# A change to a kernel

A Trainium2 kernel in raw Bass. Each change is traced through the code before it is run; then its result is given, and at the end why.

## The inputs

From the reference program:

~~~python
kernel_name = 'mk_flamingo_gated_d1_seqx_r4_0a0707'
~~~

The reference program's inputs, by name, type and shape:

~~~text
x: float32 [4, 1024, 256]
ctx_768: float32 [4, 154, 192]
mask_BxS2_bk0: bool [4, 154]
g_xattn: float32 [1]
g_ffn: float32 [1]
L0_xattn_W_q: float32 [256, 512]
L0_xattn_W_k: float32 [192, 512]
L0_xattn_W_v: float32 [192, 512]
L0_xattn_W_o: float32 [512, 256]
L0_xattn_b_o: float32 [256]
L0_ffn_gate_w: float32 [32, 256]
L0_ffn_e_bias: float32 [32]
L0_ffn_up_w: float32 [32, 128, 256]
L0_ffn_down_w: float32 [32, 256, 128]
L0_ffn_shared_up_w: float32 [512, 256]
L0_ffn_shared_down_w: float32 [256, 512]
~~~

## The kernel

This version passes the check below. Parts that the changes do not touch are left out, as marked.

~~~python
from contextlib import ExitStack
import concourse.bass as bass
from concourse import mybir
F32 = mybir.dt.float32
BF16 = mybir.dt.bfloat16
I32 = mybir.dt.int32
U32 = mybir.dt.uint32
U8 = mybir.dt.uint8
ALU = mybir.AluOpType
ACT = mybir.ActivationFunctionType
AX_X = mybir.AxisListType.X
P = 128
# ... lines 13 to 17 left out
N_TOK, D = 4096, 256
NB, J = 4, 154
NH, DH, INNER = 8, 64, 512
KC, MC = D // P, INNER // P
NE, NG, GE, TOPG, TOPK = 32, 8, 4, 4, 6
NT = N_TOK // P
TB = 4
# ... lines 25 to 31 stand in the diff
REGION = N_TOK + P
# ... lines 33 to 50 stand in the diff
AHEAD, STORE_LAG = 8, 15
R_ID, R_W, R_TO, R_BASE, ROW = D, D + TOPK, D + 2 * TOPK, D + 3 * TOPK, D + 3 * TOPK + 2
GAP, FULL = 5, 3
DVE_NORM = tuple(t for t in range(10, NT) if t % 4 in (2, 3))
ACT_NORM = tuple(t for t in range(10, NT) if t % 4 in (0, 1))
ROW_0 = DUMMY - TOPK * N_TOK
EARLY, EARLY_PAIRS, XT_EARLY = 10, 14, 16
SEG_END = (EARLY, EARLY, 12, 16, 20, 24, 28, 30, 31, NT)
NSEG = len(SEG_END)
NTAB = -(-NSEG // 4)
# ... lines 61 to 69 left out
LATE = [(i, s) for i in range(FULL, NBLK) for s in range(8) if i >= GAP or s >= 4][:-2 * TB]
SHARED_STEP = {10 + 11 * k // 3: task for k, task in enumerate(LATE)}
LAST = NBLK - 1
def flamingo_block(nc, x, x_t, ctx_t, mask, g_xattn, g_ffn, w_q, w_k, w_v, w_o, b_o, gate_t, e_bias,
# ... lines 74 to 76 left out
    rows = nc.dram_tensor("routed_rows", [DUMMY + NE * P + P, ROW], F32, kind="Internal").ap()
    parts = nc.dram_tensor("token_parts", [TOPK * N_TOK + N_TILES * P, D], F32, kind="Internal").ap()
    part_tiles = parts[0:TOPK * N_TOK, :].rearrange("(t p k) d -> t p (k d)", p=P, k=TOPK)
    with ExitStack() as ctx:
        def sb(name, shape, dt):
            return ctx.enter_context(nc.sbuf_tensor(name, shape, dt))
        def sem(name):
            return ctx.enter_context(nc.semaphore(name))
        ps = ctx.enter_context(nc.psum_tensor("ps", [P, 8, 512], F32))
        x_all = sb("x_all", [P, NT, D], F32)
        big = sb("big", [P, TAIL + 4 * TB * P + TB * ROW + 432], F32)
        xt_in = big[:, 0:V_AT].rearrange("p (t c n) -> p t c n", t=NT, c=KC)
        v_all = [big[:, V_AT + b * V_SIZE:V_AT + (b + 1) * V_SIZE] for b in range(NB)]
        k_all = big[:, K_AT:PROB_AT].rearrange("p (m n) -> p m n", m=MC)
        att_t = big[:, ATT_AT:ATT_AT + INNER]
        w_exp = big[:, 0:TAIL].rearrange("p (e n) -> p e n", e=NE)
        w_shared = sb("w_shared", [P, 2048], F32)
        up_sh = w_shared[:, 0:1024].rearrange("p (c s n) -> p c s n", c=KC, s=4)
        down_sh = w_shared[:, 1024:2048].rearrange("p (s n) -> p s n", s=4)
        gate_w = sb("gate_w", [P, KC, NE], F32)
# ... lines 97 to 102 left out
        bias_o = sb("bias_o", [P, D], F32)
# ... lines 104 to 106 left out
        ones_bf = sb("ones_bf", [P, P], BF16)
# ... lines 108 to 113 left out
        mask_bf = sb("mask_bf", [P, NB, J], BF16)
        mv2 = sb("mv2", [P, 2 * TB, 2], F32)
        rstd2 = sb("rstd2", [P, TB], F32)
        x_n1 = sb("x_n1", [P, 2, D], F32)
        x1t = sb("x1t", [P, KC, P], F32)
        mean_w = x1t[:, 1, :]
        q_t = [big[:, Q_AT:ATT_AT].rearrange("p (m n) -> p m n", m=MC),
               x_n1[:, :, :].rearrange("p a d -> p (a d)").rearrange("p (m n) -> p m n", m=MC)]
# ... lines 122 to 132 left out
        att = sb("att", [P, 3 * NCH * P], F32)
        prob = [att[:, 0:NCH * P], att[:, NCH * P:2 * NCH * P], big[:, PROB_AT:Q_AT]]
        x_n2c = att[:, 0:TB * ROW].rearrange("p (t d) -> p t d", t=TB)
        prob_t = att[:, 2 * NCH * P:3 * NCH * P]
# ... lines 137 to 139 left out
        x2t = [a.rearrange("p (c n) -> p c n", c=KC) for a in (
            hid_0[:, 0:1024], hid_0[:, 1024:2048], mid[:, 0:1024], mid[:, 1024:2048], mid[:, 2048:3072],
            mid[:, 12 * ROW:12 * ROW + 1024], mid[:, 12 * ROW + 1024:12 * ROW + 2048], att[:, 2816:3840])]
        sums = big[:, 0:N_LAST * TOPK * D].rearrange("p (r k d) -> p r k d", r=N_LAST, k=TOPK)
        parts_sb = [a.rearrange("p (k d) -> p k d", k=TOPK) for a in (
            big[:, TAIL:TAIL + TOPK * D], big[:, TAIL + TOPK * D:TAIL + 2 * TOPK * D],
            x_n2[:, :, :].rearrange("p t d -> p (t d)")[:, 0:TOPK * D])]
# ... lines 147 to 150 left out
        score, biased, key = [routing[:, i * P:(i + 1) * P].rearrange("p (t e) -> p t e", t=TB) for i in (1, 2, 3)]
# ... lines 152 to 162 left out
        y_sb = [hid_0[:, i * 512:(i + 1) * 512] for i in range(4)] + [
            hot[:, :, :, :].rearrange("p t k e -> p (t k e)")[:, 256:768],
            picked[:, :, :, :].rearrange("p t k e -> p (t k e)")[:, 0:512],
            x_n2[:, :, :].rearrange("p t d -> p (t d)")[:, TOPK * D:TOPK * D + 512],
            big[:, TAIL + 2 * TOPK * D:TAIL + 2 * TOPK * D + 512]]
        mask_u8 = picked[:, :, :, :].rearrange("p t k e -> p (t k e)")[:, 0:NB * J // 4].bitcast(U8)
# ... lines 169 to 196 left out
        wk, wv, wq, wo = [flat[:, i * 1024:(i + 1) * 1024].rearrange("p (c n) -> p c n", c=n)
                          for i, n in enumerate((2, 2, KC, MC))]
        ctx_w = mid[:, 0:2 * NB * WIN].rearrange("p (c b w) -> p c b w", c=2, b=NB)
# ... lines 200 to 214 left out
        s_ready = sem("constants_ready")
        s_tanh = sem("tanh_ready")
        s_mask = sem("mask_row_ready")
        s_wos = sem("output_weights_scaled")
        s_xb = sem("output_bias_added")
        s_mp = sem("map_psum")
        s_ma = sem("map_saved_by_act")
# ... lines 222 to 227 stand in the diff
        s_max = sem("max_ready")
        s_exp = sem("exp_ready")
        s_rs = sem("sum_inverted")
        s_pn = sem("prob_ready")
        s_pnv = sem("prob_ready_by_dve")
        s_pna = sem("prob_ready_by_act")
        s_ptp = sem("prob_t_first_and_rest_psum")
        s_pt = sem("prob_t")
        s_at = sem("heads_out_t")
        s_av = sem("attn_out_psum")
        s_x1 = sem("residual_ready")
# ... lines 239 to 276 left out
        s_pp = sem("parts_psum")
        s_fin = sem("tile_finished")
        s_st = sem("output_stored")
        norm_sets = [x_n2[:, 0:TB, :], x_n2[:, TB:2 * TB, :], x_n2b, x_n2c]
        def normed_blk(b):
            return norm_sets[b % 3 if b < NBLK - 1 else 3]
# ... lines 283 to 289 stand in the diff
            return 4 if i < LAST else s
        def ring_row(p):
            return ring[:, p % AHEAD, :, :] if p % AHEAD < 6 else ring_end[:, p % AHEAD - 6, :, :]
        def xt(p):
            return xt_early[p % 2] if p < XT_EARLY else xt_late[:, p % 2, :]
        block = ctx.enter_context(nc.Block())
        def map_groups():
            for b in range(0, NB, 2):
                for m in range(MC):
# ... lines 299 to 304 left out
            return (g + 2) // 2 if eng == 0 else (g + 1) // 2
        @block.sync
        def _(sp):
            def load_x(i):
                sp.dma_start(x_all[:, 8 * i:8 * i + 8, :], x_tiles[:, 8 * i:8 * i + 8, :]).then_inc(s_x[i], 16)
            def load_x_t(i):
# ... lines 311 to 317 stand in the diff
            sp.dma_start(wv, w_v).then_inc(s_wv, 16)
            load_ctx(2)
            sp.dma_start(wq, w_q).then_inc(s_wq, 16)
            load_x(0)
            load_x_t(0)
            sp.dma_start(wo, w_o).then_inc(s_wo, 16)
# ... lines 324 to 326 left out
            sp.wait_ge(s_ready, 1)
            sp.dma_start(rows[DUMMY:DUMMY + NE * P, :].rearrange("(t p) d -> p t d", p=P),
                         pad_row[:].unsqueeze(1).broadcast_to([P, NE, ROW])).then_inc(s_zf, 16)
            sp.dma_start(w_shared[:], w_sh).then_inc(s_sh, 16)
            for i in range(2):
                sp.wait_ge(s_hq, NT // 2 * (i + 1))
                sp.dma_start(w_exp[:, 8 * i:8 * i + 8, :], w_moe[:, 8 * i:8 * i + 8, :]).then_inc(s_we[i], 16)
            sp.wait_ge(s_av, NT)
            sp.dma_start(w_exp[:, 16:NE, :], w_moe[:, 16:NE, :]).then_inc(s_we[2], 16)
            sp.wait_ge(s_end, 1)
            regs = [[sp.alloc_register(f"sp_row_{i}_{j}") for j in range(4)] for i in range(4)]
            def pad_ends(q):
                sp.load(regs[q % 4], end_i[0:1, 4 * q:4 * q + 4])
                for j in range(4):
                    at = sp.snap(regs[q % 4][j], min_val=0, max_val=DUMMY)
                    sp.dma_start(rows[bass.ds(at, P), :], pad_row[:]).then_inc(s_zf, 16)
            for q in range(5):
                pad_ends(q)
            for i in range(3):
                sp.wait_ge(s_sca[i], 16 * 24)
            sp.wait_ge(s_row, 1)
            sp.wait_ge(s_up, 4 * 4)
            def load_rows(p):
                if p % 2 == 0:
                    sp.load(regs[p // 2 % 4], row_i[0:1, 2 * p:2 * p + 4])
                if p >= AHEAD:
                    sp.wait_ge(s_rt, p - AHEAD + 1)
                    sp.wait_ge(s_pick, (p - AHEAD) // 2 + 1)
                for j in range(2):
                    at = sp.snap(regs[p // 2 % 4][p % 2 * 2 + j], min_val=0, max_val=DUMMY + NE * P)
                    sp.dma_start(ring_row(p)[:, j, :], rows[bass.ds(at, P), :]).then_inc(s_ld[p % AHEAD], 16)
            def store(t):
                sp.wait_ge(s_fin, t + 1)
                sp.dma_start(out_tiles[t], x_all[:, t, :]).then_inc(s_st, 16)
            for p in range(N_PAIRS):
                if p == 2048 // (2 * ROW):
                    pad_ends(6)
                    sp.wait_ge(s_up, 4 * 5)
# ... lines 365 to 368 left out
                if p == EARLY_PAIRS:
                    for i in range(3):
                        sp.wait_ge(s_sca[i], 16 * 24 * len(range(i, NBLK, 3)))
                    sp.wait_ge(s_zf, 16 * (NE + 1))
# ... lines 373 to 375 left out
            sp.wait_ge(s_ed, N_PAIRS)
            for i in range(N_LAST):
# ... lines 378 to 381 left out
                if t in SEG_END:
                    done = DONE[SEG_END.index(t) + 1] if t < SEG_END[-2] else N_PAIRS
                    for j in range(8):
                        sp.wait_ge(s_ys[j], 32 * -(-(done - j) // 8))
                sp.dma_start(sums[:, i, :, :].rearrange("p k d -> p (k d)"), part_tiles[NT - N_LAST + i]).then_inc(s_pl2[i], 16)
            sp.wait_ge(s_st, 16 * NT)
        @block.gpsimd
# ... lines 389 to 396 stand in the diff
            for r in range(3):
                nc.gpsimd.memset(norm_sets[r][:, :, R_BASE:ROW], 0.0)
            nc.gpsimd.memset(run[:], 0.0)
            nc.gpsimd.memset(group_2[:, :, NG:12], -BIG)
            nc.gpsimd.memset(masked[:, :, NE:NE + 2], -BIG)
            nc.gpsimd.memset(mean_w, 1.0 / D).then_inc(s_clr, 1)
# ... lines 403 to 408 left out
            def normalise(T):
                pool.wait_ge(s_rs, T + 1)
                p3 = prob[T % 3].rearrange("p (h j) -> p h j", h=NH)[:, :, 0:J]
                nc.gpsimd.tensor_tensor(p3, p3, rsum[:, T % 2, :].unsqueeze(2).broadcast_to([P, NH, J]),
                                        ALU.mult).then_inc(s_pn, 1)
            def scatter(i):
# ... lines 415 to 417 left out
                nc.gpsimd.indirect_dma_start(
                    rows, bass.IndirectOffsetOnAxis(ap=slots[:, t, k:k + 1], axis=0), normed(t), None
                ).then_inc(s_sca[t // TB % 3], 16)
            def slot_step(T, k):
                if k == 0:
                    pool.wait_ge(s_hq, T + 2)
                elif k == 1 and T < NT:
                    pool.wait_ge(s_sc, T + 1)
                elif k == 2:
                    pool.wait_ge(s_ptp, 2 * T - 3)
                elif k == 3:
                    pool.wait_ge(s_av, T - 2)
                elif k == 4:
                    pool.wait_ge(s_ptp, 2 * T - 2)
                elif k == 5:
                    pool.wait_ge(s_pt, 3 * T - 3)
# ... lines 434 to 448 left out
            pool.wait_ge(s_rk, NBLK - 1)
# ... lines 450 to 463 left out
            pool.wait_ge(s_x2p, NBLK)
            two_rows(first + 18)
            pool.wait_ge(s_lg, NBLK)
            two_rows(first + 20)
            pool.wait_ge(s_lt, NBLK)
# ... lines 469 to 475 left out
            pool.wait_ge(s_rk, NBLK)
# ... lines 477 to 500 left out
            for p in range(N_PAIRS):
# ... lines 502 to 505 left out
                for j in range(2):
                    nc.gpsimd.indirect_dma_start(
                        parts, bass.IndirectOffsetOnAxis(ap=place[:, p // 2 % 8, p % 2 * 2 + j:p % 2 * 2 + j + 1], axis=0),
                        y_sb[p % 8][:, j * D:(j + 1) * D], None,
                        bounds_check=bound, oob_is_err=False).then_inc(s_ys[p % 8], 16)
        @block.scalar
        def _(act):
            A = nc.scalar
            act.dma_start(gates[:, 0:1], g_xattn.partition_broadcast(P)).then_inc(s_const, 16)
            act.dma_start(gates[:, 1:2], g_ffn.partition_broadcast(P)).then_inc(s_const, 16)
            act.dma_start(cst[:], consts).then_inc(s_const, 16)
            act.dma_start(bias_o[:], b_o.partition_broadcast(P)).then_inc(s_const, 16)
            act.dma_start(bias_e[:], e_bias.partition_broadcast(P)).then_inc(s_const, 16)
            act.dma_start(gate_w[:], gate_t).then_inc(s_const, 16)
# ... lines 520 to 526 stand in the diff
                bank = RING_BANKS[g % 7]
                act.wait_ge(s_mp, g + 1)
                if g == FIRST_Q + 3:
                    save_q(0)
                if g == 6:
                    act.wait_ge(s_const, 16 * 6)
                    A.activation(tanh_g[:], gates[:], ACT.Tanh).then_inc(s_tanh, 1)
                    act.drain()
                if g == 12:
                    act.wait_ge(s_wo, 16)
                    A.activation(wo, wo, ACT.Copy, scale=tanh_g[:, 0:1]).then_inc(s_wos, 1)
                if kind == "k":
# ... lines 539 to 545 stand in the diff
                if q == 0 and T >= 3:
                    act.wait_ge(s_ptp, 2 * T - 4)
                for i in range(BANK_H[q]):
                    h = BANK_0[q] + i
                    ins = A.activation(prob[T % 3][:, h * JP:h * JP + J], ps[:, q, i * J:(i + 1) * J], ACT.Exp,
                                       bias=nmax[:, T % 2, h:h + 1], scale=rstd1[:, T:T + 1], accum_out=esum[:, T % 2, h:h + 1])
                ins.then_inc(s_exp, 1)
            def normalise(T):
                act.wait_ge(s_rs, T + 1)
                for h in range(NH):
                    p1 = prob[T % 3][:, h * JP:h * JP + J]
                    ins = A.activation(p1, p1, ACT.Copy, scale=rsum[:, T % 2, h:h + 1])
                ins.then_inc(s_pna, 1)
            def save_prob_t(T, g):
                if g <= 1:
                    act.wait_ge(s_ptp, 2 * T + g + 1)
# ... lines 562 to 571 stand in the diff
                    act.wait_ge(s_dn, 2 * (i - 1))
                h = h_shared[i][:, s, :]
                A.activation(h, ps[:, s, :], ACT.Relu).then_inc(s_relu, 1)
                act.drain()
                A.activation(h, h, ACT.Square).then_inc(s_h, 1)
            def hidden_late(i, s):
                act.wait_ge(s_up, 4 * i + s + 1)
# ... lines 579 to 581 left out
                A.activation(h, ps[:, up_bank(i, s), :], ACT.Relu).then_inc(s_relu, 1)
                act.drain()
                A.activation(h, h, ACT.Square).then_inc(s_h, 1)
            def save_x2t(b, j):
                act.wait_ge(s_x2p, b + 1)
                if b == NBLK - 1:
                    act.wait_ge(s_av, NT)
                A.activation(x2t[b][:, :, 256 * j:256 * j + 256].rearrange("p c (t n) -> p c t n", t=2),
                             ps[:, x2t_bank(b, j), :].rearrange("p (t c n) -> p c t n", t=2, c=KC), ACT.Copy).then_inc(s_x2t, 1)
            def logits_exp(b):
# ... lines 592 to 594 left out
                A.activation(exp_t[:], ps[:, 5, 0:P], ACT.Exp, scale=-1.0).then_inc(s_le, 1)
            for T in range(NT + 3):
# ... lines 597 to 602 left out
                if T % 4 == 3 and T >= 7:
                    save_x2t((T - 7) // 4, 0)
                    save_x2t((T - 7) // 4, 1)
                    exps(T, 0)
                    save_prob_t(T - 2, 1)
                    save_prob_t(T - 2, 2)
                    exps(T, 1)
                    exps(T, 2)
# ... lines 611 to 621 stand in the diff
                    logits_exp((T - 7) // 4)
            act.wait_ge(s_av, NT)
            for i in range(2):
                for s in range(4):
                    hidden(i, s)
            save_x2t(7, 0)
            save_x2t(7, 1)
# ... lines 629 to 632 left out
            def save_rows_t(p):
# ... lines 634 to 638 left out
                A.activation(xt(p), ps[:, p % 2, :], ACT.Copy).then_inc(s_xts, 1)
            regs = [[act.alloc_register(f"act_exp_{i}_{j}") for j in range(4)] for i in range(2)]
            def copy_up(p):
# ... lines 642 to 647 left out
                for j in range(2):
                    e = act.snap(regs[p // 2 % 2][p % 2 * 2 + j], min_val=0, max_val=NE - 1)
                    ins = A.activation(w_up[p % 2][:, j, :], w_exp[:, bass.ds(e, 1), 0:256].rearrange("p a n -> p (a n)"), ACT.Copy)
                ins.then_inc(s_ewu, 1)
            def save_out(p):
# ... lines 653 to 658 left out
                for j in range(2):
                    ins = A.activation(y_sb[p % 8][:, j * D:(j + 1) * D], ps[:, 6, j * D:(j + 1) * D], ACT.Copy,
                                       scale=pair_w[:, p // 2 % 8, j, 0:1])
                ins.then_inc(s_ey[0], 1)
            def load_parts(t):
# ... lines 664 to 670 left out
                for k in range(0, TOPK, 2):
                    act.dma_start(parts_sb[t % 3][:, k:k + 2, :].rearrange("p k d -> p (k d)"),
                                  part_tiles[t][:, k * D:(k + 2) * D]).then_inc(s_pl[t % 3], 16)
# ... lines 674 to 692 left out
        def _(dve):
            V = nc.vector
            def newton(var, y, a, half, tmp):
                V.tensor_scalar(a, var, EPS, None, ALU.add)
                V.tensor_scalar(half, var, EPS, -0.5, ALU.add, ALU.mult)
# ... lines 698 to 702 left out
                for _ in range(3):
                    V.tensor_tensor(a, y, y, ALU.mult)
                    dve.drain()
                    V.tensor_tensor(a, a, half, ALU.mult)
# ... lines 707 to 709 left out
            def constants():
# ... lines 711 to 713 left out
                V.tensor_scalar(mask_bf[:].rearrange("p b j -> p (b j)"), mask_u8, -1.0, MASKED / DH, ALU.add, ALU.mult).then_inc(s_mask, 1)
# ... lines 715 to 726 left out
            def norm_in_scale(a, b):
                dve.drain()
                n = slice(a, b)
                newton(mv1[:, n, 1], rstd1[:, n], nwt[:, 0, n], nwt[:, 1, n], nwt[:, 2, n])
            for g, (kind, b, n) in enumerate(groups):
                if g % 2 == 0:
                    continue
                bank = RING_BANKS[g % 7]
                dve.wait_ge(s_mp, g + 1)
                if kind == "k":
# ... lines 737 to 743 stand in the diff
                    norm_in_scale(0, 4)
                if g == 7:
                    constants()
# ... lines 747 to 753 stand in the diff
                    norm_in_scale(4, 8)
            def maxima(T, q):
                if q == 0:
                    dve.wait_ge(s_sc, T + 1)
                h, n = BANK_0[q], BANK_H[q]
                V.tensor_reduce(nmax[:, T % 2, h:h + n], ps[:, q, 0:n * J].rearrange("p (a j) -> p a j", a=n),
# ... lines 760 to 766 left out
            def normalise(T):
                p3 = prob[T % 3].rearrange("p (h j) -> p h j", h=NH)[:, :, 0:J]
                V.tensor_tensor(p3, p3, rsum[:, T % 2, :].unsqueeze(2).broadcast_to([P, NH, J]), ALU.mult).then_inc(s_pnv, 1)
            def residual_add(T):
                dve.wait_ge(s_av, T + 1)
                dve.wait_ge(s_xb, T + 1)
                V.tensor_tensor(x_all[:, T, :], ps[:, 7, 0:D], x_all[:, T, :], ALU.add).then_inc(s_x1, 1)
# ... lines 774 to 778 left out
            def norm_out(b):
                mv, y = mv2[:, b % 2 * TB:(b % 2 + 1) * TB, :], rstd2[:]
                a, half, tmp = [nwt[:, i, 0:TB] for i in range(3)]
# ... lines 782 to 784 left out
                V.tensor_scalar(half, mv[:, :, 1], EPS, -0.5, ALU.add, ALU.mult)
# ... lines 786 to 802 left out
                V.tensor_tensor(a, a, half, ALU.mult)
# ... lines 804 to 811 left out
                for _ in range(2):
                    V.tensor_tensor(a, y, y, ALU.mult)
                    dve.drain()
                    V.tensor_tensor(a, a, half, ALU.mult)
# ... lines 816 to 818 left out
                if 3 <= b < NBLK - 1:
                    dve.wait_ge(s_x2p, b - 2)
                    dve.wait_ge(s_sca[b % 3], 16 * 24 * (b // 3))
                for i in range(TB):
                    T = TB * b + i
                    V.tensor_scalar(normed(T)[:, 0:D], x_all[:, T, :], mv[:, i, 0:1], rstd2[:, i:i + 1],
                                    ALU.subtract, ALU.mult).then_inc(s_xn2, 1)
# ... lines 826 to 829 left out
            def add_late(t):
                dve.wait_ge(s_dn2, t - TB * FULL + 1)
                V.scalar_tensor_tensor(x_all[:, t, :], ps[:, down_bank(t), t % 2 * D:(t % 2 + 1) * D], tanh_g[:, 1:2], x_all[:, t, :],
                                       ALU.mult, ALU.add).then_inc(s_acc2, 1)
            first, other, low, chosen = [grp[:, i, :, :] for i in range(4)]
# ... lines 835 to 841 left out
            def router_groups():
# ... lines 843 to 848 left out
                V.tensor_tensor(low, mn[:, :, 0:16:2], mn[:, :, 1:16:2], ALU.max)
                dve.drain()
                V.tensor_tensor(other, other, low, ALU.max)
# ... lines 852 to 880 left out
            def router_slots(b):
                dve.wait_ge(s_rk, b + 1)
                V.tensor_tensor(key[:], ps[:, 5, 0:P].rearrange("p (t e) -> p t e", t=TB),
# ... lines 884 to 888 left out
                V.tensor_tensor(key[:], key[:], sel[:], ALU.mult)
                V.tensor_tensor(live, live, run_d[:], ALU.add)
                dve.drain()
                for i in range(TB):
                    V.max(best[:, i, :], key[:, i, :])
# ... lines 894 to 896 left out
                if TB * b + 3 in SEG_END:
                    seg = SEG_END.index(TB * b + 3) + 1
                    V.tensor_tensor(run[:, seg * NE:(seg + 1) * NE], live, sel[:, 3, :], ALU.subtract)
                if TB * b + 2 in SEG_END:
                    seg = SEG_END.index(TB * b + 2) + 1
                    V.tensor_tensor(run[:, seg * NE:(seg + 1) * NE], live, run_h[:], ALU.subtract)
                    if TB * b + 2 == EARLY:
                        V.tensor_tensor(run[:, (seg + 1) * NE:(seg + 2) * NE], live, run_h[:], ALU.subtract)
                if TB * (b + 1) in SEG_END[:-1]:
                    seg = SEG_END.index(TB * (b + 1)) + 1
                    V.tensor_copy(run[:, seg * NE:(seg + 1) * NE], live)
                V.tensor_tensor(hot[:], key[:].unsqueeze(2).broadcast_to([P, TB, TOPK, NE]),
# ... lines 909 to 982 left out
            V.tensor_tensor(tiles_bf[:], tiles_c[:, 0, :, :], tiles_c[:, 1, :, :], ALU.subtract)
            V.tensor_tensor(tiles_f, tiles_c[:, 0, :, :], tiles_c[:, 1, :, :], ALU.subtract).then_inc(s_til, 1)
# ... lines 985 to 990 left out
            V.tensor_tensor(excl[:], cum[:], tiles_f[:, :, 0], ALU.subtract)
            V.tensor_tensor(skip[:], tiles_c[:, 0, :, 0], cum[:], ALU.subtract)
            dve.drain()
            for a, (_, n) in enumerate(TABLES):
# ... lines 995 to 998 left out
            for a, (_, n) in enumerate(TABLES):
# ... lines 1000 to 1008 left out
            def pick_rows(q):
# ... lines 1010 to 1013 left out
                at = 2 * q % AHEAD
                r = (ring[:, at:at + 2, :, :] if at < 6 else ring_end).rearrange("p a j d -> p (a j) d")
# ... lines 1016 to 1031 left out
            def save_out(p):
# ... lines 1033 to 1038 left out
                V.tensor_tensor(y_sb[p % 8].rearrange("p (j d) -> p j d", j=2),
                                ps[:, 7, :].rearrange("p (j d) -> p j d", j=2),
                                w.unsqueeze(2).broadcast_to([P, 2, D]), ALU.mult).then_inc(s_ey[1], 1)
            def add_parts(t, step):
# ... lines 1043 to 1046 left out
                elif step == 1:
# ... lines 1048 to 1085 left out
            for i in range(2, N_LAST):
# ... lines 1087 to 1090 left out
                dve.drain()
                V.tensor_tensor(x_all[:, t, :], x_all[:, t, :], g[:, 0, :], ALU.add)
                dve.drain()
                dve.wait_ge(s_pp, i - 1)
                V.tensor_tensor(x_all[:, t, :], ps[:, t % 4, 0:D], x_all[:, t, :], ALU.add).then_inc(s_fin, 1)
        @block.tensor
        def _(pe):
# ... lines 1098 to 1104 stand in the diff
                if T % 8 == 0:
                    pe.wait_ge(s_xt[T // 8], 16)
                if T >= 1:
                    pe.wait_ge(s_q, T)
                if T >= 9 and T % TB == 1:
# ... lines 1110 to 1117 stand in the diff
                if g >= 7:
                    pe.wait_ge((s_ma, s_mv)[(g - 7) % 2], saved((g - 7) % 2, g - 7))
                if kind == "k":
# ... lines 1121 to 1143 stand in the diff
                    queries(0).then_inc(s_hq, 1)
            queries(1).then_inc(s_hq, 1)
            pe.wait_ge(s_ma, saved(0, len(groups) - 1))
            pe.wait_ge(s_mv, saved(1, len(groups) - 1))
            pe.wait_ge(s_mask, 1)
            def bank_free(T, q):
                if T >= 1:
                    pe.wait_ge(s_exp, 3 * T - 2 + q)
            def mask_row(b, q):
                r = slice(0, DH) if q == 0 else slice(DH, 2 * DH)
                return M(ps[:, q, 0:BANK_H[q] * J].rearrange("p (h j) -> p h j", j=J), ones_bf[r, :],
                         mask_bf[r, b:b + 1, :].broadcast_to([DH, BANK_H[q], J]), start=True, stop=False,
                         skip_group_check=True)
            def head(T, m, half):
                b = T // (NT // NB)
                h = HALVES[m][half]
                q = 0 if h < BANK_0[1] else 1 if h < BANK_0[2] else 2
                r = slice(half * DH, (half + 1) * DH)
                at = (h - BANK_0[q]) * J
                return M(ps[:, q, at:at + J], q_t[T % 2][r, m, :], k_all[r, m, b * J:(b + 1) * J], start=False, stop=True,
                         skip_group_check=True)
            def scores(T):
                b = T // (NT // NB)
                pe.wait_ge(s_q, T + 1)
# ... lines 1168 to 1180 left out
            def probs_t(T, g):
                if g == 0:
                    if T in DVE_NORM:
                        pe.wait_ge(s_pnv, DVE_NORM.index(T) + 1)
                    elif T in ACT_NORM:
                        pe.wait_ge(s_pna, ACT_NORM.index(T) + 1)
                    else:
                        pe.wait_ge(s_pn, T + 1)
                    if T >= 1:
# ... lines 1190 to 1226 stand in the diff
                    T = TB * b + 2 * j + i
                    for c in range(KC):
                        ins = nc.tensor.transpose(ps[:, x2t_bank(b, j), i * 256 + c * P:i * 256 + (c + 1) * P],
                                                  normed(T)[:, c * P:(c + 1) * P], ident)
                if j == 1:
                    ins.then_inc(s_x2p, 1)
            def logits(b):
                pe.wait_ge(s_x2t, 2 * b + 2)
                for c in range(KC):
                    for i in range(TB):
                        ins = M(ps[i * NE:(i + 1) * NE, 5, 0:P], gate_w[:, c, :], x2t[b][:, c, i * P:(i + 1) * P],
                                start=c == 0, stop=c == KC - 1, skip_group_check=True)
# ... lines 1239 to 1242 left out
            def ranks(b):
# ... lines 1244 to 1247 left out
                M(o, tri_bf[:], sel[:], start=True, stop=False, skip_group_check=True)
                M(o, ones_bf[:], live.unsqueeze(1).broadcast_to([P, TB, NE]), start=False, stop=False, skip_group_check=True)
                for i in range(TB - 1):
                    ins = M(o[:, i + 1:TB, :], ones_bf[:], sel[:, i:i + 1, :].broadcast_to([P, TB - 1 - i, NE]),
                            start=False, stop=i == TB - 2, skip_group_check=True)
                ins.then_inc(s_rk, 1)
            def up(i, s):
# ... lines 1255 to 1257 left out
                if i == 0 and s == 3:
                    pe.wait_ge(s_pt, 3 * NT)
                if s == 0:
                    pe.wait_ge(s_x2t, 2 * i + 2)
                if i >= 1:
                    pe.wait_ge(s_relu, 4 * i + s - 3)
                for c in range(KC):
                    ins = M(ps[:, s, :], up_sh[:, c, s, :], x2t[i][:, c, :], start=c == 0, stop=c == KC - 1)
                ins.then_inc(s_up, 1)
            def down(i, h):
# ... lines 1268 to 1274 stand in the diff
                    for s in range(4):
                        ins = M(ps[:, 6 + h, t % 2 * D:(t % 2 + 1) * D], h_shared[i][:, s, t * P:(t + 1) * P], down_sh[:, s, :],
                                start=s == 0, stop=s == 3, skip_group_check=True)
                ins.then_inc(s_dn, 1)
            def up_late(i, s):
                if s == 0:
# ... lines 1281 to 1283 left out
                for c in range(KC):
                    ins = M(ps[:, up_bank(i, s), :], up_sh[:, c, s, :], x2t[i][:, c, :], start=c == 0, stop=c == KC - 1)
                ins.then_inc(s_up, 1)
            def down_late(t):
# ... lines 1288 to 1291 left out
                elif t > TB * FULL:
                    pe.wait_ge(s_acc2, t - TB * FULL)
                h = h_odd if t // TB == FULL else h_late
                for s in range(4):
                    ins = M(ps[:, down_bank(t), t % 2 * D:(t % 2 + 1) * D], h[:, s, t % TB * P:(t % TB + 1) * P], down_sh[:, s, :],
                            start=s == 0, stop=s == 3, skip_group_check=True)
                ins.then_inc(s_dn2, 1)
            for T in range(NT + 3):
                if T < NT:
                    scores(T)
                elif T == NT + 1:
                    for s in range(3):
                        up(0, s)
                elif T == NT + 2:
# ... lines 1306 to 1344 left out
            pe.wait_ge(s_slot, NBLK)
            for a, (s, n) in enumerate(TABLES):
                for i in range(2):
                    at = 2 * (i * NTAB + a)
                    M(ps[0:n, 4, at:at + 2], run[:, (s + 1 - i) * NE:(s + 1 - i) * NE + n], ones_bf[:, 0:2], start=True, stop=True,
                      skip_group_check=True)
            M(ps[:, 4, 32:32 + NE], ones_bf[:], live, start=True, stop=True, skip_group_check=True).then_inc(s_cnt, 1)
            down(2, 1)
            pe.wait_ge(s_til, 1)
            for a, (_, n) in enumerate(TABLES):
                at = 64 + 2 * a
                for i in range(a):
                    M(ps[0:n, 4, at:at + 2], ones_bf[:, 0:n], tiles_bf[:, i, :], start=i == 0, stop=False, skip_group_check=True)
                ins = M(ps[0:n, 4, at:at + 2], cst[0:n, C_CUM:C_CUM + n], tiles_f[0:n, a, :], start=a == 0, stop=True,
                        skip_group_check=True)
# ... lines 1360 to 1362 left out
            for a, (_, n) in enumerate(TABLES):
                pe.wait_ge(s_pst, a + 1)
                M(ps[:, 5, 0:N_TILES], skip_m[0:n, a * P:(a + 1) * P], inside[0:n, a, 0:N_TILES], start=a == 0,
                  stop=a == NTAB - 1, skip_group_check=True)
            for a, (_, n) in enumerate(TABLES):
                ins = M(ps[0:2, 5, 256:256 + N_TILES], cst[0:n, C_EXP:C_EXP + 2], inside[0:n, a, 0:N_TILES], start=a == 0,
                        stop=a == NTAB - 1, skip_group_check=True)
# ... lines 1370 to 1378 left out
            def rows_t(p):
# ... lines 1380 to 1382 left out
                for j in range(2):
                    for c in range(KC):
# ... lines 1385 to 1389 left out
            def expert_up(p):
# ... lines 1391 to 1394 left out
                for j in range(2):
                    for c in range(KC):
                        ins = M(ps[:, 2 + p % 2, j * P:(j + 1) * P], w_up[p % 2][:, j, c * P:(c + 1) * P],
                                xt(p)[:, j * 256 + c * P:j * 256 + (c + 1) * P],
                                start=c == 0, stop=c == KC - 1, skip_group_check=True)
                return ins
            def expert_down(p):
# ... lines 1402 to 1408 left out
                for j in range(2):
                    e = expert(p, j)
                    ins = M(ps[:, 6 + p % 2, j * D:(j + 1) * D], h_t[p % 3][:, j * P:(j + 1) * P],
                            w_exp[:, bass.ds(e, 1), 256:512].rearrange("p a n -> p (a n)"),
                            start=True, stop=True, skip_group_check=True)
# ... lines 1414 to 1435 left out
            for t in range(2, N_LAST):
                pe.wait_ge(s_pl2[t], 16)
                for k in range(2, TOPK):
                    ins = M(ps[:, t, 0:D], ident, sums[:, t, k, :], start=k == 2, stop=k == TOPK - 1)
# ... lines 1440 to 1442 left out
def kernel(x, ctx_768, mask_BxS2_bk0, g_xattn, g_ffn, L0_xattn_W_q, L0_xattn_W_k, L0_xattn_W_v, L0_xattn_W_o,
# ... lines 1444 to 1456 left out
    def by_halves(a):
        a = np.asarray(a, f32)
        return a.reshape(a.shape[0], NH, DH)[:, [h for pair in HALVES for h in pair], :].reshape(a.shape[0], -1)
    up, down = np.asarray(L0_ffn_up_w), np.asarray(L0_ffn_down_w)
    ups = up.transpose(2, 0, 1).reshape(KC, P, NE, P).transpose(1, 2, 0, 3).reshape(P, NE, 2 * P)
    downs = down.transpose(2, 0, 1)
    sup = np.asarray(L0_ffn_shared_up_w).reshape(4, P, KC, P).transpose(3, 2, 0, 1).reshape(P, -1)
    sdn = np.asarray(L0_ffn_shared_down_w).reshape(D, 4, P).transpose(2, 1, 0).reshape(P, -1)
# ... lines 1465 to 1478 left out
    arrays = {
        "x": x.reshape(-1, D),
        "x_t": x.reshape(NT, P, KC, P).transpose(3, 0, 2, 1),
        "ctx_t": by_rows(np.asarray(ctx_768).transpose(2, 0, 1).reshape(-1, NB * J), 2),
        "mask": np.asarray(mask_BxS2_bk0),
        "g_xattn": np.asarray(g_xattn), "g_ffn": np.asarray(g_ffn),
        "w_q": by_rows(by_halves(L0_xattn_W_q), KC), "w_k": by_rows(by_halves(L0_xattn_W_k), 2),
        "w_v": by_rows(L0_xattn_W_v, 2), "w_o": by_rows(L0_xattn_W_o, MC),
        "b_o": np.asarray(L0_xattn_b_o), "gate_t": by_rows(np.asarray(L0_ffn_gate_w).T, KC),
# ... lines 1488 to 1502 left out
~~~

## The check

Each version is built for the chip and then run in the instruction-level simulator with its race detector on. The run must end, and the outputs must be finite and agree with the reference within bounds. A version can fail by a data race, a semaphore race, a deadlock, NaN or inf, wrong values, a read of memory that it has not written, or a refusal by the build. The simulator fills memory that was never written with NaN and refuses most reads of bytes that still belong to an earlier tile. The race detector takes semaphore waits and drains, with what follows from them, as order. Queue order serves between TensorE's matmuls and transposes, except in the row-tile case below; on another engine it does not order a compute instruction's write after an earlier compute instruction's read, whatever the distance. It also counts as data races, when nothing orders them, two engines on one PSUM bank and 32-partition quadrant, reads included; two matmuls from different row tiles of one tiling mode into one bank and quadrant; and two Pool instructions in which different Q7 cores both read or both write the same 16 partitions, the cores being counted from each operand's start partition. A wait on an engine's compute instruction covers its earlier compute instructions. Most reads of SBUF or PSUM bytes last written under another tensor's name are refused, padding included.

## Change 1, to the kernel above

~~~diff
--- before.py
+++ after.py
@@ -25,7 +25,6 @@
 NBLK = NT // TB
 JP = 160
 NCH = NH * JP // P
-N_WIN = 8
 BANK_H = (3, 2, 3)
 BANK_0 = (0, 3, 5)
 HALVES = ((0, 4), (1, 5), (2, 6), (3, 7))
@@ -33,18 +32,21 @@
 N_TILES = 224
 N_PAIRS = N_TILES // 2
 DUMMY = NE * REGION
-WIN = P + J + P
-V_SIZE = N_WIN * P
+KEY_0, V_SIZE = 32, INNER + 2 * P
+WIN = KEY_0 + P + DH
 V_AT = NT * D
 K_AT = V_AT + NB * V_SIZE
 PROB_AT = K_AT + MC * NB * J
 Q_AT = PROB_AT + NCH * P
 ATT_AT = Q_AT + MC * P
 TAIL = NE * 512
-RING_BANKS = (0, 1, 2, 3, 4, 5, 7)
+RING_BANKS = (0, 1, 2, 3, 6, 5, 7)
 FIRST_Q = 11
-HEAD_ORDER = ((0, 0), (1, 1), (0, 1), (1, 2), (2, 2), (3, 3), (2, 3), (3, 4), (4, 5), (5, 6), (4, 6), (5, 7), (6, 7),
-              (7, 8), (6, 8), (7, 9))
+HEADS_BANK = (7, 6)
+CHUNKS = (1, 2, 3, 6, 7, 8, 0, 4, 5, 9)
+FULL_KEYS = ((0, 0, 0), (3, 4, P))
+LOWER_KEYS = ((0, 1, INNER), (1, 1, INNER + P), (2, 3, 2 * P), (1, 2, 3 * P))
+UPPER_KEYS = ((2, 2, 2 * P), (1, 1, 3 * P), (2, 3, INNER), (3, 3, INNER + P))
 C_EYE, C_IOTA, C_BASE, C_TRI, C_CUM, C_TILE, C_EXP, C_SEG, C_PAD, C_DST = 0, 128, 160, 192, 320, 448, 672, 673, 674, 675
 C_UP = C_DST + TB * TOPK
 WARM = 56
@@ -222,6 +224,7 @@
         s_mv = sem("map_saved_by_dve")
         s_var = sem("variance_taken")
         s_hq = sem("queries_and_heads_out_psum")
+        s_turn = sem("heads_first_half_rows")
         s_q = sem("queries")
         s_sc = sem("scores_psum")
         s_half = sem("bank_1_writes_of_upper_rows")
@@ -283,7 +286,7 @@
         def normed(t):
             return normed_blk(t // TB)[:, t % TB, :]
         def x2t_bank(b, j):
-            return 5 if j == 0 else 6 if b < NBLK - 1 else 4
+            return 5 if j == 0 else 4
         def down_bank(t):
             return 4 if t >= NT - TB and t % 2 else 5
         def up_bank(i, s):
@@ -311,7 +314,7 @@
                 sp.dma_start(xt_in[:, 8 * i:8 * i + 8, :, :], x_t[:, 8 * i:8 * i + 8, :, :]).then_inc(s_xt[i], 16)
             def load_ctx(b):
                 for c in range(2):
-                    sp.dma_start(ctx_w[:, c, b:b + 2, P:P + J],
+                    sp.dma_start(ctx_w[:, c, b:b + 2, KEY_0:KEY_0 + J],
                                  ctx_t[:, c, b * J:(b + 2) * J].rearrange("p (b j) -> p b j", b=2)).then_inc(s_ctx[b // 2], 16)
             load_ctx(0)
             sp.dma_start(wk, w_k).then_inc(s_wk, 16)
@@ -389,8 +392,8 @@
         def _(pool):
             nc.gpsimd.memset(ones_bf[:], 1.0).then_inc(s_ones, 1)
             for c in range(2):
-                nc.gpsimd.memset(ctx_w[:, c, :, 0:P], 0.0)
-                nc.gpsimd.memset(ctx_w[:, c, :, P + J:WIN], 0.0)
+                nc.gpsimd.memset(ctx_w[:, c, :, 0:KEY_0], 0.0)
+                nc.gpsimd.memset(ctx_w[:, c, :, KEY_0 + J:WIN], 0.0)
             for r in range(3):
                 nc.gpsimd.memset(prob[r].rearrange("p (h j) -> p h j", h=NH)[:, :, J:JP], 0.0)
             nc.gpsimd.memset(pad_row[:], 0.0)
@@ -520,7 +523,7 @@
             act.dma_start(mask_u8, mask.rearrange("b j -> (b j)").partition_broadcast(P)).then_inc(s_mrow, 16)
             def save_q(T):
                 act.wait_ge(s_hq, T + 1)
-                A.activation(q_t[T % 2].rearrange("p m n -> p (m n)"), ps[:, 6, :], ACT.Copy).then_inc(s_q, 1)
+                A.activation(q_t[T % 2].rearrange("p m n -> p (m n)"), ps[:, 4, :], ACT.Copy).then_inc(s_q, 1)
             for g, (kind, b, n) in enumerate(groups):
                 if g % 2:
                     continue
@@ -539,7 +542,8 @@
                     A.activation(k_all[:, n, 2 * b * J:2 * (b + 1) * J], ps[:, bank, 0:2 * J], ACT.Copy,
                                  scale=DH ** -0.5).then_inc(s_ma, 1)
                 else:
-                    A.activation(v_all[b][:, 512 * n:512 * n + 512], ps[:, bank, :], ACT.Copy).then_inc(s_ma, 1)
+                    w = 2 * P if n else INNER
+                    A.activation(v_all[b][:, INNER * n:INNER * n + w], ps[:, bank, 0:w], ACT.Copy).then_inc(s_ma, 1)
             def exps(T, q):
                 if q < 2:
                     act.wait_ge(s_max, 2 * T + q + 1)
@@ -562,10 +566,11 @@
                 if g == 0 and T >= 1:
                     act.wait_ge(s_hq, T + 4)
                 n = 256 if g == 2 else 512
-                A.activation(prob_t[:, 512 * g:512 * g + n], ps[:, 3 + g % 2, 0:n], ACT.Copy).then_inc(s_pt, 1)
+                A.activation(prob_t[:, 512 * g:512 * g + n], ps[:, (3, 6, 3)[g], 0:n], ACT.Copy).then_inc(s_pt, 1)
             def save_heads(T):
                 act.wait_ge(s_hq, T + 5)
-                A.activation(att_t, ps[:, 7, :], ACT.Copy).then_inc(s_at, 1)
+                A.activation(att_t.rearrange("p (a n) -> p a n", a=2), ps[:, HEADS_BANK[1]:HEADS_BANK[0] + 1, D:2 * D],
+                             ACT.Copy).then_inc(s_at, 1)
             def hidden(i, s):
                 act.wait_ge(s_up, 4 * i + s + 1)
                 if s == 0 and i >= 2:
@@ -611,11 +616,15 @@
                 else:
                     if T < NT:
                         exps(T, 0)
-                        exps(T, 1)
-                        exps(T, 2)
+                        if T % 4 != 1:
+                            exps(T, 1)
                     if 2 <= T < NT + 2:
                         save_prob_t(T - 2, 1)
                         save_prob_t(T - 2, 2)
+                    if T < NT:
+                        if T % 4 == 1:
+                            exps(T, 1)
+                        exps(T, 2)
                 if T - 1 in ACT_NORM:
                     normalise(T - 1)
                 if T % 4 == 3 and T >= 7:
@@ -737,7 +746,8 @@
                     V.tensor_scalar(k_all[:, n, 2 * b * J:2 * (b + 1) * J], ps[:, bank, 0:2 * J], DH ** -0.5, None,
                                     ALU.mult).then_inc(s_mv, 1)
                 else:
-                    V.tensor_copy(v_all[b][:, 512 * n:512 * n + 512], ps[:, bank, :]).then_inc(s_mv, 1)
+                    w = 2 * P if n else INNER
+                    V.tensor_copy(v_all[b][:, INNER * n:INNER * n + w], ps[:, bank, 0:w]).then_inc(s_mv, 1)
                 if g == 5:
                     stats(0)
                     stats(2)
@@ -747,7 +757,7 @@
                 if g == 11:
                     dve.wait_ge(s_wm, 1)
                     for c in range(KC):
-                        ins = V.tensor_tensor(wq[:, c, :], wq[:, c, :], ps[:, 6, :], ALU.subtract)
+                        ins = V.tensor_tensor(wq[:, c, :], wq[:, c, :], ps[:, 4, :], ALU.subtract)
                     ins.then_inc(s_wc, 1)
                     stats(4)
                     stats(6)
@@ -1098,7 +1108,7 @@
             M = nc.tensor.matmul
             pe.wait_ge(s_ones, 1)
             for i in range(WARM):
-                M(ps[:, 6, 0:P], ones_bf[:], ones_bf[:], start=True, stop=True)
+                M(ps[:, 4, 0:P], ones_bf[:], ones_bf[:], start=True, stop=True)
             pe.wait_ge(s_clr, 1)
             pe.wait_ge(s_wk, 16)
             def queries(T):
@@ -1110,8 +1120,29 @@
                     pe.wait_ge(s_x2t, 2 * ((T - 9) // TB) + 2)
                 for m in range(MC):
                     for c in range(KC):
-                        ins = M(ps[:, 6, m * P:(m + 1) * P], wq[:, c, m * P:(m + 1) * P], xt_in[:, T, c, :],
+                        ins = M(ps[:, 4, m * P:(m + 1) * P], wq[:, c, m * P:(m + 1) * P], xt_in[:, T, c, :],
                                 start=c == 0, stop=c == KC - 1, skip_group_check=True)
+                return ins
+            def two_heads(h, c):
+                return wv[:, c, :].rearrange("p (g n) -> p g n", g=2)[:, :, h * DH:(h + 1) * DH]
+            def map_half(b, bank, half, h, key, at, c):
+                return M(ps[half * DH:(half + 1) * DH, bank, at:at + P], ctx_w[:, c, b, KEY_0 + key:KEY_0 + key + DH], two_heads(h, c),
+                         start=c == 0, stop=c == 1, skip_group_check=True)
+            def values_map(b, bank):
+                for h, key, at in ((0, 0, 0), (3, KEY_0, P)):
+                    for c in range(2):
+                        M(ps[:, bank, at:at + P], ctx_w[:, c, b, KEY_0 + key:KEY_0 + key + P], two_heads(h, c), start=c == 0,
+                          stop=c == 1, skip_group_check=True)
+                for h, low, high, at in ((2, DH, 0, 2 * P), (1, KEY_0 + DH, KEY_0, 3 * P)):
+                    for c in range(2):
+                        map_half(b, bank, 0, h, low, at, c)
+                        ins = map_half(b, bank, 1, h, high, at, c)
+                return ins
+            def ends_map(b, bank):
+                for h, key, at in ((0, P, 0), (1, -KEY_0, P)):
+                    for c in range(2):
+                        map_half(b, bank, 0, h, key, at, c)
+                        ins = map_half(b, bank, 1, h + 2, key, at, c)
                 return ins
             for g, (kind, b, n) in enumerate(groups):
                 bank = RING_BANKS[g % 7]
@@ -1121,23 +1152,17 @@
                     if n == 0:
                         pe.wait_ge(s_ctx[b], 32)
                     for c in range(2):
-                        ins = M(ps[:, bank, 0:2 * J], wk[:, c, n * P:(n + 1) * P], ctx_w[:, c, 2 * b:2 * b + 2, P:P + J],
+                        ins = M(ps[:, bank, 0:2 * J], wk[:, c, n * P:(n + 1) * P], ctx_w[:, c, 2 * b:2 * b + 2, KEY_0:KEY_0 + J],
                                 start=c == 0, stop=c == 1)
                 else:
                     if b == 0 and n == 0:
                         pe.wait_ge(s_wv, 16)
-                    for w in range(4 * n, 4 * n + 4):
-                        h, ch = w // 2, (w + 1) // 2
-                        win = P + ch * P - h * JP
-                        for c in range(2):
-                            ins = M(ps[:, bank, w % 4 * P:(w % 4 + 1) * P], ctx_w[:, c, b, win:win + P],
-                                    wv[:, c, :].rearrange("p (g n) -> p g n", g=2)[:, :, h * DH:(h + 1) * DH],
-                                    start=c == 0, stop=c == 1, skip_group_check=True)
+                    ins = (ends_map if n else values_map)(b, bank)
                 ins.then_inc(s_mp, 1)
                 if g == FIRST_Q - 2:
                     pe.wait_ge(s_wq, 16)
                     for c in range(KC):
-                        ins = M(ps[:, 6, :], mean_w, wq[:, c, :], start=c == 0, stop=c == KC - 1)
+                        ins = M(ps[:, 4, :], mean_w, wq[:, c, :], start=c == 0, stop=c == KC - 1)
                     ins.then_inc(s_wm, 1)
                 if g == FIRST_Q + 2:
                     pe.wait_ge(s_wc, 1)
@@ -1190,37 +1215,53 @@
                         pe.wait_ge(s_pt, 3 * T)
                 elif g == 2:
                     pe.wait_ge(s_pt, 3 * T + 1)
-                for c in range(4 * g, min(4 * g + 4, NCH)):
-                    ins = nc.tensor.transpose(ps[:, (3, 4, 3)[g], c % 4 * P:(c % 4 + 1) * P],
+                for i in range(4 * g, min(4 * g + 4, NCH)):
+                    c = CHUNKS[i]
+                    ins = nc.tensor.transpose(ps[:, (3, 6, 3)[g], i % 4 * P:(i % 4 + 1) * P],
                                               prob[T % 3][:, c * P:(c + 1) * P], ident)
                 if g != 1:
                     ins.then_inc(s_ptp, 1)
+            def head_piece(T, q, rows, piece, start, stop=False):
+                h, c, at = piece
+                n, at = CHUNKS.index(5 * q + c) * P, at + q * DH
+                return M(ps[h % 2 * DH:(h % 2 + 1) * DH, HEADS_BANK[q], D + h // 2 * P:D + (h // 2 + 1) * P],
+                         v_all[T // (NT // NB)][rows, at:at + DH], prob_t[rows, n:n + P], start=start, stop=stop, skip_group_check=True)
             def heads_out(T):
-                b = T // (NT // NB)
+                every, lower, upper = slice(0, P), slice(0, DH), slice(DH, P)
                 if T >= 1:
                     pe.wait_ge(s_x1, T)
-                for i, (h, c) in enumerate(HEAD_ORDER):
-                    if i in (0, 7, 13):
-                        pe.wait_ge(s_pt, 3 * T + (0, 7, 13).index(i) + 1)
-                    at = (h % 4 + c % 5) * P + h // 4 * DH
-                    ins = M(ps[h % 2 * DH:(h % 2 + 1) * DH, 7, h // 2 * P:(h // 2 + 1) * P], v_all[b][:, at:at + DH],
-                            prob_t[:, c * P:(c + 1) * P], start=c * P <= h * JP, stop=(c + 1) * P >= h * JP + J,
-                            skip_group_check=True)
+                pe.wait_ge(s_pt, 3 * T + 1)
+                head_piece(T, 0, lower, LOWER_KEYS[0], True)
+                head_piece(T, 0, lower, LOWER_KEYS[1], True)
+                pe.wait_ge(s_pt, 3 * T + 2)
+                head_piece(T, 1, upper, UPPER_KEYS[0], True)
+                head_piece(T, 1, upper, UPPER_KEYS[1], True)
+                for i in (2, 3):
+                    head_piece(T, 0, lower, LOWER_KEYS[i], False)
+                    ins = head_piece(T, 1, upper, UPPER_KEYS[i], False)
+                ins.then_inc(s_turn, 1)
+                for i in range(2):
+                    head_piece(T, 0, every, FULL_KEYS[i], False)
+                pe.wait_ge(s_pt, 3 * T + 3)
+                for i in range(2):
+                    head_piece(T, 1, every, FULL_KEYS[i], False)
+                pe.wait_ge(s_turn, T + 1)
+                for i in range(4):
+                    head_piece(T, 1, lower, LOWER_KEYS[i], False, True)
+                    ins = head_piece(T, 0, upper, UPPER_KEYS[i], False, True)
                 ins.then_inc(s_hq, 1)
             def attn_out(T):
                 pe.wait_ge(s_at, T + 1)
                 if T == 0:
                     pe.wait_ge(s_wos, 1)
                 for m in range(MC):
-                    ins = M(ps[:, 7, 0:D], att_t[:, m * P:(m + 1) * P], wo[:, m, :], start=m == 0, stop=m == MC - 1,
+                    ins = M(ps[:, 7, 0:D], att_t[:, (m + 2) % MC * P:((m + 2) % MC + 1) * P], wo[:, m, :], start=m == 0, stop=m == MC - 1,
                             skip_group_check=True)
                 ins.then_inc(s_av, 1)
             def normed_2_t(b, j):
                 pe.wait_ge(s_xn2, TB * b + 2 * j + 2)
-                if j == 1 and b < NBLK - 1:
+                if j == 1:
                     pe.wait_ge(s_q, min(TB * b + 9, NT))
-                elif j == 1:
-                    pe.wait_ge(s_pt, 3 * NT)
                 elif b >= 1:
                     pe.wait_ge(s_rkr, b)
                 for i in range(2):
@@ -1268,7 +1309,7 @@
                 if h == 0:
                     pe.wait_ge(s_h, 4 * i + 4)
                 if i == 0:
-                    pe.wait_ge((s_q, s_x1)[h], NT)
+                    pe.wait_ge((s_at, s_x1)[h], NT)
                 else:
                     pe.wait_ge(s_acc, 2 * i - 1 + h)
                 for t in (2 * h, 2 * h + 1):
~~~

### Trace

1. The diff in order.
   - Constants: `N_WIN` goes. `WIN` 410→224, `V_SIZE` 1024→768, ring bank 4→6. New `CHUNKS` and key tables.
   - New semaphore `s_turn`.
   - `x2t_bank(b, 1)` becomes 4 for every b.
   - `load_ctx` and the Pool memsets use offset `KEY_0`.
   - `save_q`, the `wq` correction, warm-up and `queries` move from bank 6 to 4.
   - Map saves take width 512 or 256.
   - `save_prob_t` and `probs_t` use banks (3,6,3) in chunk order `CHUNKS`.
   - `save_heads` reads columns 256:512 of banks 6 and 7.
   - ACT moves `exps(T, 1)`/`exps(T, 2)` after the `prob_t` saves.
   - New map matmuls, new `heads_out`, permuted `att_t` chunks in `attn_out`, changed waits in `normed_2_t` and `down`.

2. Layout of `big`: V_AT=8192, K_AT=8192+3072=11264, PROB_AT=11264+2464=13728, Q_AT=15008, ATT_AT=15520, end 16032. TAIL is 16384, so the last expert load (columns 8192:16384) now covers `att_t` too. It waits `s_av` NT. `attn_out(31)` is then done, and it followed `s_at` 32, so every read and write of v, k, prob[2], q_t[0] and att_t is over. The earlier loads touch only 0:8192 under unchanged `s_hq` waits. Closed.

3. Is every byte of `ctx_w` written? Columns 0:32 and 186:224 get zeros, 32:186 the DMA. Highest reads: key 128 window is 160:224; head 3 is 64:192; head 1 low is 128:192; key -32 is 0:64. All lie inside 224.

4. Do the values match the probabilities? Head h starts at 160h.
   - Head 0: chunk 0 rows 0:128 keys 0.. (`FULL (0,0,0)`); chunk 1 lower, keys 128:192, map at INNER. Keys from 154 are zeros, so head 1's rows 32:64 do not leak in.
   - Head 1: chunk 1 lower, keys -32:32 (INNER+P); chunk 1 upper, keys 32:96 (3P half 1, `high=KEY_0`); chunk 2 lower, keys 96:160 (3P half 0, `low=KEY_0+DH`).
   - Head 2: chunk 2 upper keys 0:64; chunk 3 lower keys 64:128; chunk 3 upper keys 128:192 (ends half 1, h+2=2).
   - Head 3: chunk 3 upper keys -32:32; chunk 4 all rows keys 32:160.
   
   For q=1 the chunk is 5+c and the column offset +64, which `two_heads` fills with head h+4. All coverage is exact.

5. Map banks: `values_map` fills 4×128 columns on both halves, `ends_map` 2×128. The saves read 512 and 256. The two halves interleave c=0, c=0, c=1, c=1, but lie in different quadrants, so by the Trainium skill's PSUM page one `start` does not clear the other's bits. All have K=128, so row tiles do not differ. The group list is left out; the old windows `4 * n .. 4 * n + 3` over eight windows imply n in {0,1}.

6. Is `prob_t` ready for each piece? Slots: group 0 chunks 1,2,3,6; group 1 chunks 7,8,0,4; group 2 chunks 5,9. After 3T+1: chunk 1 twice. After 3T+2: chunks 7,6,3,8,2,8, then FULL 0,4. After 3T+3: FULL 5,9. The tail uses 6,6,8,7 and 2,1,3,3. Each follows its wait. Overwriting: `save_prob_t(T, 0)` waits `s_hq` T+4, which is `heads_out(T-1)`.

7. Start bits. Bank 7: `LOWER_KEYS[0]` (partitions 0:64) and `[1]` (64:128) start, clearing the bank in all four quadrants. Head 2 and head 3 columns first arrive with start=False onto clear bits and overwrite. Head 1's second piece adds. Bank 6: `UPPER_KEYS[0]` is head 2 on 0:64, `[1]` head 1 on 64:128, both starting. Head 3 then overwrites at [3], head 0 at FULL. No later start occurs within the tile. Some regions never get stop=True (head 0 in bank 7, head 3 in bank 6), but `last_mm` has no effect by that page, and the group check is skipped.

8. Row tiles. Bank 7 takes lower pieces, FULL, then upper; bank 6 upper, FULL, lower. The lower/upper switch follows `pe.wait_ge(s_turn, T + 1)`, on the last upper piece; `LOWER_KEYS[3]` was issued before it, so the wait covers both families. Is FULL against a half piece a race? FULL has K=128, another tiling mode, and the stated conflict is between row tiles of one mode. Queue order serves the rest. A stricter reading of "across row tiles" would flag it; that stays a small risk. `s_turn` has one increment per tile, all from PE, so no increment is ambiguous.

9. Between tiles in bank 7: `attn_out` waits `s_at`; the DVE residual read ends before `s_x1` T, which the next `heads_out` awaits. That also orders tile T-1's upper pieces before tile T's lower ones, through `s_hq`, `s_at`, `s_av` and `s_x1`.

10. Bank 6 between tiles: the first q=1 piece comes after `s_pt` 3T+2, so ACT has read group 1. Does `probs_t(T+1, 1)` overwrite heads before `save_heads(T)` has read them? `probs_t` has no wait of its own for g=1, so the PE queue must put it after `attn_out(T)`, which waits `s_at` T+1. Those loop lines are left out. Pool's `slot_step` waits list, in order, `s_ptp` 2T-3, `s_av` T-2, `s_ptp` 2T-2, which puts `attn_out(T-3)` between group 0 and the end of group 2 of tile T-2. Groups 1 and 2 share one increment, suggesting they sit together after it, but the printed code does not prove it.

11. `save_heads` puts bank 6 (heads 4 to 7) in att chunks 0,1 and bank 7 in 2,3. `attn_out` pairs m=0 with chunk 2, 1 with 3, 2 with 0, 3 with 1. Correct. The ACT operand is [128,2,256] on both sides, fp32 PSUM read, legal.

12. Bank 4: queries and x2t. `normed_2_t(b, 1)` waits `s_q` min(4b+9, 32), and `queries(4b+9)` waits `s_x2t` 2b+2, the old pairing in another bank. For b=7 all queries are saved. Could b=7 overwrite b=6, now in the same bank? `logits(6)` waited `s_x2t` 14, and `s_rkr` 7, awaited by j=0 of b=7, lies behind it. Closed. Mean, correction and queries(0) are ordered by `s_wm`, `s_wc`; the ring no longer uses bank 4.

13. `down(0, 0)` writes bank 6 after `s_at` 32, which covers ACT's earlier bank 6 reads. Deadlock? It also needs `s_h` 4, which ACT gives only after `s_av` NT, so it already stood after the last `attn_out`.

14. ACT reorder: for T%4==1, `exps(T,1)` now follows the saves. These need `s_ptp` 2T-2, hence PE past `scores(T)`, whose `bank_free` needs only tile T-1's exps. The T%4==3 branch has this same order. Increments of `s_exp` remain 0,1,2 in order, so `bank_free` still counts the right bank. No cycle.

15. Weighing: values, layouts, start bits and row-tile turns close. The riskiest new access is the group 1 transpose into bank 6 after `save_heads`, closed by `pe.wait_ge(s_at, T + 1)` in `attn_out` if the queue order is as `slot_step` suggests. Next is the mixed tiling mode of FULL pieces. No failure follows from the printed lines, so the forecast is a pass, with a data race as the alternative.

Verdict before the run: it passes the check (chance of passing: 77 in 100).

### Result

The version passed the check. It also gave the right result on a Trainium2 chip.

## Why change 1 passed

A near version failed with a data race:

~~~text
PsumBankConflict: PSUM bank conflict (core 0): PE WRITE(ps) and the earlier PE WRITE(ps) both use PSUM bank 7, partitions 0-31, and nothing orders them: the earlier instruction is PE instruction #243 and engine PE is only synchronized with PE instructions through #229. PSUM collision: two Tensor Engine matmuls from different row tiles (stationary operands at SBUF partitions 64 and 0, tiling mode 64x64) write the same PSUM bank quadrant (partitions 0-63 and 0-63) without ordering. The PE array runs different row tiles of one tiling mode concurrently; on trn2 this is NRT error 1004 (PSUM_COLLISION) at 4 or more fp32 columns per matmul and silently wrong sums at 1-2 columns.
[cut]
~~~

From that version to this one (the hunks that bear on the fault; 10 others are left out):

~~~diff
--- before.py
+++ after.py
@@ -41,7 +41,7 @@
 ATT_AT = Q_AT + MC * P
 TAIL = NE * 512
-RING_BANKS = (0, 1, 2, 3, 4, 5, 7)
+RING_BANKS = (0, 1, 2, 3, 6, 5, 7)
 FIRST_Q = 11
-HEADS_BANK = (5, 7)
+HEADS_BANK = (7, 6)
 CHUNKS = (1, 2, 3, 6, 7, 8, 0, 4, 5, 9)
 FULL_KEYS = ((0, 0, 0), (3, 4, P))
@@ -225,4 +225,5 @@
         s_var = sem("variance_taken")
         s_hq = sem("queries_and_heads_out_psum")
+        s_turn = sem("heads_first_half_rows")
         s_q = sem("queries")
         s_sc = sem("scores_psum")
@@ -1228,13 +1229,16 @@
             def heads_out(T):
                 every, lower, upper = slice(0, P), slice(0, DH), slice(DH, P)
+                if T >= 1:
+                    pe.wait_ge(s_x1, T)
                 pe.wait_ge(s_pt, 3 * T + 1)
                 head_piece(T, 0, lower, LOWER_KEYS[0], True)
                 head_piece(T, 0, lower, LOWER_KEYS[1], True)
-                head_piece(T, 1, upper, UPPER_KEYS[1], True)
                 pe.wait_ge(s_pt, 3 * T + 2)
                 head_piece(T, 1, upper, UPPER_KEYS[0], True)
+                head_piece(T, 1, upper, UPPER_KEYS[1], True)
                 for i in (2, 3):
                     head_piece(T, 0, lower, LOWER_KEYS[i], False)
-                    head_piece(T, 1, upper, UPPER_KEYS[i], False)
+                    ins = head_piece(T, 1, upper, UPPER_KEYS[i], False)
+                ins.then_inc(s_turn, 1)
                 for i in range(2):
                     head_piece(T, 0, every, FULL_KEYS[i], False)
@@ -1242,4 +1246,5 @@
                 for i in range(2):
                     head_piece(T, 1, every, FULL_KEYS[i], False)
+                pe.wait_ge(s_turn, T + 1)
                 for i in range(4):
                     head_piece(T, 1, lower, LOWER_KEYS[i], False, True)
~~~

The fragile place is `heads_out`: 64-row pieces starting at partitions 64 and 0 add into the same bank and columns. The deciding rule is in the message and in the Trainium skill's PSUM page: different row tiles of one tiling mode may not write one bank and quadrant unordered. Queue order does not serve there.

In the near version `HEADS_BANK` was `(5, 7)`, so bank 7 held the q=1 heads: upper pieces first, lower pieces after the `every` pieces. The waits between them were on `s_pt`. Those show only that ACT copied transposes issued earlier, not that the upper pieces ended. The message fits: PE is synchronized through #229 while the earlier write is #243. Among the printed matmuls into bank 7 only the 64-row calls of `head_piece` have 64 rows and 64 output partitions, so tiling mode 64x64 with stationary operands at 64 and 0 names an upper piece and a lower piece. The message does not name the source lines, so which two of them collided is not shown.

This version puts `ins.then_inc(s_turn, 1)` on the last upper piece and `pe.wait_ge(s_turn, T + 1)` before the four closing pairs. `LOWER_KEYS[3]` was issued just before that upper piece, so one wait orders both turns: upper to lower in bank 6, lower to upper in bank 7. Across tiles, `pe.wait_ge(s_x1, T)` at the head of `heads_out`, with `s_at` and `s_av` behind it, orders the last pieces of one tile before the next. A run of this version with only the `s_turn` wait removed: not run.

The trace in hindsight. The forecast was right. Step 8 decided it: it found the row-tile turn in both banks and closed it with `pe.wait_ge(s_turn, T + 1)`; step 9 closed the turn between tiles in bank 7, and the same chain of `s_hq`, `s_at`, `s_av` and `s_x1` covers bank 6, which the step does not say. Step 14 names only `exps(T, 1)` for T%4==1: `exps(T, 2)` now also follows the saves, wherever the `else` branch makes them, and the same argument covers it. Step 10 rested on left-out loop lines, step 5 on the left-out group list, and step 12 on `s_rkr`, whose increment is not printed. The simulator pass settles step 10's doubt for the checker, and step 8's doubt that an `every` piece next to a 64-row piece might be flagged. The chip gave the right result.

To carry over. When matmuls of one tiling mode over fewer contraction rows from different start partitions accumulate into one PSUM bank and quadrant, look for a wait or an explicit drain that covers the last piece of the earlier row tile, at each switch within a tile and between tiles; a wait on another engine's copy of older transposes does not cover it.
